# GpSimd delay instruction between ring-slot waits and indirect gathers in the GAT edge phase

A Trainium2 kernel in raw Bass, reviewed for correctness before it was run.

## The reference

~~~python
import numpy as np
import jax
import jax.numpy as jnp
def _softmax(x, axis=-1):
    return jax.nn.softmax(x, axis=axis)
def _gelu(x):
    return jax.nn.gelu(x, approximate=True)
def _silu(x):
    return jax.nn.silu(x)
def _sigmoid(x):
    return jax.nn.sigmoid(x)
def _layernorm(x, axis=-1, eps=1e-05):
    m = jnp.mean(x, axis=axis, keepdims=True)
    v = jnp.var(x, axis=axis, keepdims=True)
    return (x - m) / jnp.sqrt(v + eps)
def _scatter_add(tgt, idx, src, axis=0):
    return tgt.at[idx].add(src)
def _segment_sum(src, seg, n):
    return jax.ops.segment_sum(src, seg, n)
kernel_name = 'mk_gnn_preln_d2_gnn_r8_443d4d'
def setup_inputs(seed: int=0):
    np.random.seed(seed)
    _w = jnp.asarray
    def _rec_inputs():
        import jax
        import jax.numpy as jnp
        _gk = jax.random.key(seed)
        x = -0.0001126 + 1 * jax.random.normal(jax.random.fold_in(_gk, 1), (6250, 256), jnp.float32)
        _s = jax.random.randint(jax.random.fold_in(_gk, 2), (50000,), 0, 6250, jnp.int32)
        _d = jax.random.randint(jax.random.fold_in(_gk, 3), (50000,), 0, 6250, jnp.int32)
        _loop = jnp.arange(6250, dtype=jnp.int32)
        src = jnp.concatenate([_s, _d, _loop])
        dst = jnp.concatenate([_d, _s, _loop])
        _o = jnp.argsort(dst, stable=True)
        src = src[_o]
        dst = dst[_o]
        edge_attr_4 = 0.00117183 + 1.0004 * jax.random.normal(jax.random.fold_in(_gk, 12), (106250, 4), jnp.float32)
        edge_attr_8 = -0.000615933 + 0.999959 * jax.random.normal(jax.random.fold_in(_gk, 13), (106250, 8), jnp.float32)
        node_vec1 = jax.random.uniform(jax.random.fold_in(_gk, 15), (6250, 1), jnp.float32, 0.0, 1)
        return (x, src, dst, edge_attr_4, edge_attr_8, node_vec1)
    x, src, dst, edge_attr_4, edge_attr_8, node_vec1 = _rec_inputs()
    def _L0_gnn_setup():
        import jax, jax.numpy as jnp
        import numpy as np
        import math
        N = 3750
        E = 75000
        MUL = 64
        NES = 8
        FCN = 64
        NUM_NEIGHBORS = 20.0
        SILU_NORM = 1.679
        INV_SQRT3 = 1.0 / math.sqrt(3.0)
        def _split(x):
            return (x[:, :MUL], x[:, MUL:].reshape(-1, MUL, 3))
        key = jax.random.key(seed)
        ks = jax.random.split(key, 16)
        inp = {'node_input': jax.random.normal(ks[0], (N, 4 * MUL), jnp.float32), 'node_attr': jnp.ones((N, 1), jnp.float32), 'edge_src': jax.random.randint(ks[1], (E,), 0, N), 'edge_dst': jax.random.randint(ks[2], (E,), 0, N), 'edge_attr': jax.random.normal(ks[3], (E, 4), jnp.float32), 'edge_scalars': jax.random.normal(ks[4], (E, NES), jnp.float32), 'sc_w0': jax.random.normal(ks[5], (MUL, MUL), jnp.float32), 'sc_w1': jax.random.normal(ks[6], (MUL, MUL), jnp.float32), 'lin1_w0': jax.random.normal(ks[7], (MUL, MUL), jnp.float32), 'lin1_w1': jax.random.normal(ks[8], (MUL, MUL), jnp.float32), 'fc_w1': jax.random.normal(ks[9], (NES, FCN), jnp.float32), 'fc_w2': jax.random.normal(ks[10], (FCN, 4 * MUL), jnp.float32), 'lin2_w00': jax.random.normal(ks[11], (MUL, MUL), jnp.float32), 'lin2_w01': jax.random.normal(ks[12], (MUL, MUL), jnp.float32), 'lin2_w10': jax.random.normal(ks[13], (MUL, MUL), jnp.float32), 'lin2_w11': jax.random.normal(ks[14], (MUL, MUL), jnp.float32)}
        return inp
    _L0_gnn_all = _L0_gnn_setup()
    _L0_gnn_in = {k: v for k, v in _L0_gnn_all.items() if k in ('sc_w0', 'sc_w1', 'lin1_w0', 'lin1_w1', 'fc_w1', 'fc_w2', 'lin2_w00', 'lin2_w01', 'lin2_w10', 'lin2_w11')}
    del _L0_gnn_all
    def _L1_gnn_setup():
        import jax, jax.numpy as jnp
        import numpy as np
        N = 6250
        E = 100000
        IN_C = 256
        HID = 64
        HEADS = 4
        NEG_SLOPE = 0.2
        def _gat_conv(x, W, att_src, att_dst, b, src, dst):
            n = x.shape[0]
            h = (x @ W).reshape(n, HEADS, HID)
            a_s = jnp.einsum('nhc,hc->nh', h, att_src)
            a_d = jnp.einsum('nhc,hc->nh', h, att_dst)
            e = jax.nn.leaky_relu(a_s[src] + a_d[dst], NEG_SLOPE)
            m = jax.ops.segment_max(e, dst, num_segments=n)
            ex = jnp.exp(e - m[dst])
            denom = jax.ops.segment_sum(ex, dst, num_segments=n)
            alpha = ex / denom[dst]
            msg = h[src] * alpha[:, :, None]
            out = jax.ops.segment_sum(msg, dst, num_segments=n)
            return out.reshape(n, HEADS * HID) + b
        key = jax.random.key(seed)
        ks = jax.random.split(key, 12)
        x = jax.random.normal(ks[0], (N, IN_C), dtype=jnp.float32)
        edge_index = jax.random.randint(ks[1], (2, E), 0, N, dtype=jnp.int64)
        s1 = 1.0 / np.sqrt(IN_C)
        W1 = jax.random.normal(ks[2], (IN_C, HEADS * HID), dtype=jnp.float32) * s1
        att_src1 = jax.random.normal(ks[3], (HEADS, HID), dtype=jnp.float32) * 0.1
        att_dst1 = jax.random.normal(ks[4], (HEADS, HID), dtype=jnp.float32) * 0.1
        b1 = jnp.zeros((HEADS * HID,), dtype=jnp.float32)
        s2 = 1.0 / np.sqrt(HEADS * HID)
        W2 = jax.random.normal(ks[5], (HEADS * HID, HEADS * HID), dtype=jnp.float32) * s2
        att_src2 = jax.random.normal(ks[6], (HEADS, HID), dtype=jnp.float32) * 0.1
        att_dst2 = jax.random.normal(ks[7], (HEADS, HID), dtype=jnp.float32) * 0.1
        b2 = jnp.zeros((HEADS * HID,), dtype=jnp.float32)
        return {'x': x, 'edge_index': edge_index, 'W1': W1, 'att_src1': att_src1, 'att_dst1': att_dst1, 'b1': b1, 'W2': W2, 'att_src2': att_src2, 'att_dst2': att_dst2, 'b2': b2}
    _L1_gnn_all = _L1_gnn_setup()
    _L1_gnn_in = {k: v for k, v in _L1_gnn_all.items() if k in ('W1', 'att_src1', 'att_dst1', 'b1', 'W2', 'att_src2', 'att_dst2', 'b2')}
    del _L1_gnn_all
    return {'x': x, 'src': src, 'dst': dst, 'edge_attr_4': edge_attr_4, 'edge_attr_8': edge_attr_8, 'node_vec1': node_vec1, 'L0_gnn_sc_w0': _L0_gnn_in['sc_w0'], 'L0_gnn_sc_w1': _L0_gnn_in['sc_w1'], 'L0_gnn_lin1_w0': _L0_gnn_in['lin1_w0'], 'L0_gnn_lin1_w1': _L0_gnn_in['lin1_w1'], 'L0_gnn_fc_w1': _L0_gnn_in['fc_w1'], 'L0_gnn_fc_w2': _L0_gnn_in['fc_w2'], 'L0_gnn_lin2_w00': _L0_gnn_in['lin2_w00'], 'L0_gnn_lin2_w01': _L0_gnn_in['lin2_w01'], 'L0_gnn_lin2_w10': _L0_gnn_in['lin2_w10'], 'L0_gnn_lin2_w11': _L0_gnn_in['lin2_w11'], 'L1_gnn_W1': _L1_gnn_in['W1'], 'L1_gnn_att_src1': _L1_gnn_in['att_src1'], 'L1_gnn_att_dst1': _L1_gnn_in['att_dst1'], 'L1_gnn_b1': _L1_gnn_in['b1'], 'L1_gnn_W2': _L1_gnn_in['W2'], 'L1_gnn_att_src2': _L1_gnn_in['att_src2'], 'L1_gnn_att_dst2': _L1_gnn_in['att_dst2'], 'L1_gnn_b2': _L1_gnn_in['b2']}
def reference(x, src, dst, edge_attr_4, edge_attr_8, node_vec1, L0_gnn_sc_w0, L0_gnn_sc_w1, L0_gnn_lin1_w0, L0_gnn_lin1_w1, L0_gnn_fc_w1, L0_gnn_fc_w2, L0_gnn_lin2_w00, L0_gnn_lin2_w01, L0_gnn_lin2_w10, L0_gnn_lin2_w11, L1_gnn_W1, L1_gnn_att_src1, L1_gnn_att_dst1, L1_gnn_b1, L1_gnn_W2, L1_gnn_att_src2, L1_gnn_att_dst2, L1_gnn_b2):
    import jax
    import jax.numpy as jnp
    def _L0_gnn_ref(node_input, node_attr, edge_src, edge_dst, edge_attr, edge_scalars, sc_w0, sc_w1, lin1_w0, lin1_w1, fc_w1, fc_w2, lin2_w00, lin2_w01, lin2_w10, lin2_w11):
        import jax, jax.numpy as jnp
        import numpy as np
        import math
        N = 3750
        E = 75000
        MUL = 64
        NES = 8
        FCN = 64
        NUM_NEIGHBORS = 20.0
        SILU_NORM = 1.679
        INV_SQRT3 = 1.0 / math.sqrt(3.0)
        def _split(x):
            return (x[:, :MUL], x[:, MUL:].reshape(-1, MUL, 3))
        n = node_input.shape[0]
        inv_mul = 1.0 / math.sqrt(MUL)
        x0, x1 = _split(node_input)
        a = node_attr
        s0 = x0 @ sc_w0 * a * inv_mul
        s1 = jnp.einsum('nuc,uv->nvc', x1, sc_w1) * a[:, :, None] * inv_mul
        y0 = x0 @ lin1_w0 * a * inv_mul
        y1 = jnp.einsum('nuc,uv->nvc', x1, lin1_w1) * a[:, :, None] * inv_mul
        h = jax.nn.silu(edge_scalars @ fc_w1 * (1.0 / math.sqrt(NES))) * SILU_NORM
        w = h @ fc_w2 * (1.0 / math.sqrt(FCN))
        w_a, w_b, w_c, w_d = (w[:, :MUL], w[:, MUL:2 * MUL], w[:, 2 * MUL:3 * MUL], w[:, 3 * MUL:])
        xg0 = y0[edge_src]
        xg1 = y1[edge_src]
        ea0 = edge_attr[:, :1]
        ea1 = edge_attr[:, 1:4]
        mid0 = w_a * xg0 * ea0
        mid1 = w_b * jnp.einsum('euc,ec->eu', xg1, ea1) * INV_SQRT3
        mid2 = (w_c * xg0)[:, :, None] * ea1[:, None, :]
        mid3 = (w_d * ea0)[:, :, None] * xg1
        mids = jnp.concatenate([mid0, mid1, mid2.reshape(-1, 3 * MUL), mid3.reshape(-1, 3 * MUL)], axis=1)
        agg = jax.ops.segment_sum(mids, edge_dst, num_segments=n)
        agg = agg * (1.0 / math.sqrt(NUM_NEIGHBORS))
        z0a = agg[:, :MUL]
        z0b = agg[:, MUL:2 * MUL]
        z1a = agg[:, 2 * MUL:5 * MUL].reshape(n, MUL, 3)
        z1b = agg[:, 5 * MUL:].reshape(n, MUL, 3)
        inv2 = 1.0 / math.sqrt(2 * MUL)
        o0 = (z0a @ lin2_w00 + z0b @ lin2_w01) * a * inv2
        o1 = (jnp.einsum('nuc,uv->nvc', z1a, lin2_w10) + jnp.einsum('nuc,uv->nvc', z1b, lin2_w11)) * a[:, :, None] * inv2
        c_s = math.sin(math.pi / 8.0)
        c_x = math.cos(math.pi / 8.0)
        out0 = c_s * s0 + c_x * o0
        out1 = c_s * s1 + c_x * o1
        return jnp.concatenate([out0, out1.reshape(n, 3 * MUL)], axis=1)
    def _L1_gnn_ref(x, edge_index, W1, att_src1, att_dst1, b1, W2, att_src2, att_dst2, b2):
        import jax, jax.numpy as jnp
        import numpy as np
        N = 6250
        E = 100000
        IN_C = 256
        HID = 64
        HEADS = 4
        NEG_SLOPE = 0.2
        def _gat_conv(x, W, att_src, att_dst, b, src, dst):
            n = x.shape[0]
            h = (x @ W).reshape(n, HEADS, HID)
            a_s = jnp.einsum('nhc,hc->nh', h, att_src)
            a_d = jnp.einsum('nhc,hc->nh', h, att_dst)
            e = jax.nn.leaky_relu(a_s[src] + a_d[dst], NEG_SLOPE)
            m = jax.ops.segment_max(e, dst, num_segments=n)
            ex = jnp.exp(e - m[dst])
            denom = jax.ops.segment_sum(ex, dst, num_segments=n)
            alpha = ex / denom[dst]
            msg = h[src] * alpha[:, :, None]
            out = jax.ops.segment_sum(msg, dst, num_segments=n)
            return out.reshape(n, HEADS * HID) + b
        loop = jnp.arange(N, dtype=edge_index.dtype)
        src = jnp.concatenate([edge_index[0], loop])
        dst = jnp.concatenate([edge_index[1], loop])
        h = _gat_conv(x, W1, att_src1, att_dst1, b1, src, dst)
        h = jax.nn.elu(h)
        h = _gat_conv(h, W2, att_src2, att_dst2, b2, src, dst)
        h = jax.nn.elu(h)
        return h
    edge_index = jnp.stack([src, dst])
    h = jnp.maximum(_layernorm(x, axis=-1), 0.0)
    x = x + _L0_gnn_ref(h, node_vec1, src, dst, edge_attr_4, edge_attr_8, L0_gnn_sc_w0, L0_gnn_sc_w1, L0_gnn_lin1_w0, L0_gnn_lin1_w1, L0_gnn_fc_w1, L0_gnn_fc_w2, L0_gnn_lin2_w00, L0_gnn_lin2_w01, L0_gnn_lin2_w10, L0_gnn_lin2_w11)
    h = jnp.maximum(_layernorm(x, axis=-1), 0.0)
    x = x + _L1_gnn_ref(h, edge_index, L1_gnn_W1, L1_gnn_att_src1, L1_gnn_att_dst1, L1_gnn_b1, L1_gnn_W2, L1_gnn_att_src2, L1_gnn_att_dst2, L1_gnn_b2)
    return x
_drawn_inputs = setup_inputs
def setup_inputs(seed=0):
    import zlib
    import numpy as np
    out = dict(_drawn_inputs(seed))
    spreads = {'L1_gnn_b1': (0.0, 0.1), 'L1_gnn_b2': (0.0, 0.1)}
    factors = {'L1_gnn_att_src1': 2.81,
     'L1_gnn_att_dst1': 8.0,
     'L1_gnn_att_src2': 8.0,
     'L1_gnn_att_dst2': 29.743}
    for name, (base, spread) in spreads.items():
        noise = np.random.default_rng([zlib.crc32(name.encode()), seed]).standard_normal(out[name].shape)
        drawn = base * np.exp(spread * noise) if base else spread * noise
        out[name] = jnp.asarray(drawn.astype(out[name].dtype))
    for name, factor in factors.items():
        out[name] = (out[name] * factor).astype(out[name].dtype)
    return out
~~~

## The kernel before

This version passed the check below.

Parts that the change does not touch are left out, as marked.

~~~python
import math
from contextlib import ExitStack
import concourse.bass as bass
from concourse import mybir
F32 = mybir.dt.float32
I32 = mybir.dt.int32
BF16 = mybir.dt.bfloat16
ALU = mybir.AluOpType
ACT = mybir.ActivationFunctionType
AX = mybir.AxisListType
P = 128
NODES, EDGES, FEAT = 6250, 106250, 256
MUL, HEADS, HID = 64, 4, 64
BLOCKS = -(-NODES // P)
TILES = -(-EDGES // P)
PAIRS = -(-TILES // 2)
STEPS = PAIRS + BLOCKS - 1
SLOTS = 2 * STEPS
CHUNKS = -(-TILES // P)
ROWS = CHUNKS * P
SLOT_CHUNKS = -(-SLOTS // P)
SLOT_COLS = SLOT_CHUNKS * P
GROUP = 16
GROUPS = SLOTS // GROUP
HEAD = HID + 1
SUMS = HEADS * HEAD
ROW = SUMS + HEADS
RING = 8
SCORED = 32
SCORED_GROUPS = SLOTS // SCORED
STEPS_IN = SCORED // 2
HALF = SCORED // 2
SELS = 4
PARTS = 3
BIG = 1e30
assert BLOCKS % 7 == 0 and SLOTS % (2 * GROUP) == 0 and TILES < ROWS and SLOTS % SCORED == 0
IN_SCALE = 1.0 / math.sqrt(MUL)
AGG_SCALE = (1.679 / math.sqrt(64)) / math.sqrt(20.0) / math.sqrt(2 * MUL) * math.cos(math.pi / 8.0)
SELF_SCALE = math.sin(math.pi / 8.0)
# ... lines 40 to 84 left out
def build(nc, a, out):
    ctx = ExitStack()
    with ctx:
        names = {}
        def sb(name, shape, dt=F32):
            return ctx.enter_context(nc.sbuf_tensor(name, shape, dt))
        def sem(name):
            names[name] = names.get(name, 0) + 1
            held = s.phase.enter_context(nc.semaphore(f"{name}_{names[name]}"))
            s.phase_sems.append(held)
            return held
        def dram(name, shape, dt=F32):
            return nc.dram_tensor(name, shape, dt, kind="Internal").ap()
# ... lines 98 to 101 left out
        def swdge(name, n, counts):
            if name not in s.sent:
                s.sent[name] = [[ctx.enter_context(nc.semaphore(f"{name}{i}")), 0] for i in range(n)]
# ... lines 105 to 109 left out
        s.passed = ctx.enter_context(nc.semaphore("waits_passed"))
# ... lines 111 to 149 left out
        s.ps = ctx.enter_context(nc.psum_tensor("ps", [P, 8, 512], F32))
# ... lines 151 to 170 left out
def setup(nc, s, a):
# ... lines 172 to 222 left out
    with nc.Block() as block:
# ... lines 224 to 266 left out
        def _(dve):
# ... lines 268 to 339 left out
            A, B, C, D, E, F = (base6[q8, n, :] for n in range(6))
# ... lines 341 to 522 left out
def conv_edges(nc, s, a):
# ... lines 524 to 528 left out
    PAIRED = SLOTS // 2
    QUADS = PAIRED // 2
# ... lines 531 to 688 left out
                messages(pair)
            for pair in range(PAIRED):
                if pair + 2 < PAIRED:
                    messages(pair + 2)
                if pair + 3 < PAIRED:
                    select(pair + 3)
                if pair:
                    add(pair - 1)
            add(PAIRED - 1)
def conv_out(nc, s, a):
    wt, wz, ld_ok, t_ok, t_sb, mm_ok, x_ok, dv, w_ok = (s.sem(n) for n in
        ("weights", "weights_zero", "res_loaded", "t_ok", "t_sb", "mm_ok", "x_ok", "dve_step", "w_ok"))
    loaded = [s.sem("res_loaded") for _ in range(2)]
    res = s.work[:, 0:512].rearrange("p (u f) -> p u f", u=2)
    zT = s.work[:, 512:1536].rearrange("p (u q n) -> p u q n", u=2, q=4)
    aout = s.work[:, 1536:1536 + BLOCKS]
    zb = s.work[:, 2048:3072].rearrange("p (u f) -> p u f", u=2)
    zc, kept = s.sem("z_copied"), s.sem("kept")
    w = s.wk[:, 0:1024].rearrange("p (q f) -> p q f", q=4)
    parts = [("lin2_w00", 0), ("lin2_w11", 1), ("lin2_w11", 2), ("lin2_w11", 3),
             ("lin2_w10", 1), ("lin2_w10", 2), ("lin2_w10", 3), ("lin2_w01", 0)]
    with nc.Block() as block:
        @block.sync
        def _(sp):
            sp.wait_ge(wz, 1)
            for n, (name, o) in enumerate(parts):
                sp.dma_start(w[n % 2 * 64:n % 2 * 64 + 64, n // 2, o * MUL:(o + 1) * MUL], a[name]).then_inc(wt, 16)
            def tile(k, u):
                if not peeled(k, 2):
                    sp.wait_ge(x_ok, k - 1)
                sp.dma_start(res[:, u, :], s.res_rows[bass.ds(k * P, P), :]).then_inc(loaded[u], 16)
                if not peeled(k, 2):
                    keep(k - 2)
            def keep(k):
                sp.dma_start(s.res_rows[bass.ds(k * P, P), :], s.xr[:, bass.ds(k, 1), :].rearrange("p o f -> p (o f)")).then_inc(kept, 16)
            run_tiles(sp, BLOCKS, 2, tile)
            for k in range(BLOCKS - 2, BLOCKS):
                sp.wait_ge(x_ok, k + 1)
                keep(k)
            sp.wait_ge(kept, 16 * BLOCKS)
        @block.tensor
        def _(pe):
            pe.wait_ge(w_ok, 1)
            def transpose(k, u):
                pe.wait_ge(zc, k + 1)
                if not peeled(k, 2):
                    pe.wait_ge(t_sb, k - 1)
                for q in range(4):
                    last = nc.tensor.transpose(s.ps[:, u, q * P:(q + 1) * P], zb[:, u, q * P:(q + 1) * P], s.ident[:, :])
                last.then_inc(t_ok, 1)
            def multiply(k, u):
                pe.wait_ge(t_sb, k + 1)
                if not peeled(k, 2):
                    pe.wait_ge(x_ok, k - 1)
                for q in range(4):
                    last = nc.tensor.matmul(s.ps[:, 2 + u, 0:FEAT], zT[:, u, q, :], w[:, q, :], start=(q == 0), stop=(q == 3))
                last.then_inc(mm_ok, 1)
            run_ahead(pe, BLOCKS, transpose, multiply)
        @block.scalar
        def _(act):
            def tile(k, u):
                if not peeled(k, 2):
                    act.wait_ge(t_ok, k - 1)
                nc.scalar.activation(zb[:, u, :], s.z[:, bass.ds(k * 512, 512)], ACT.Copy).then_inc(zc, 1)
            run_tiles(act, BLOCKS, 2, tile)
        @block.vector
        def _(dve):
            v = nc.vector
            step = Chain(dve, dv)
            v.memset(s.wk[:, 0:1024], 0.0).then_inc(wz, 1)
            step(v.tensor_scalar(aout, s.acol[:, :], AGG_SCALE, None, ALU.mult))
            dve.wait_ge(wt, 16 * 8)
            v.tensor_scalar(w[64:128, 3, 0:MUL], w[64:128, 3, 0:MUL], 1.0 / math.sqrt(3.0), None, ALU.mult).then_inc(w_ok, 1)
            def copy_t(k, u):
                dve.wait_ge(t_ok, k + 1)
                if not peeled(k, 2):
                    dve.wait_ge(mm_ok, k - 1)
                v.tensor_copy(zT[:, u, :, :].rearrange("p q n -> p (q n)"), s.ps[:, u, :]).then_inc(t_sb, 1)
            def tile(k, u):
                dve.wait_ge(mm_ok, k + 1)
                dve.wait_ge(loaded[u], (k - u) * 8 + 16)
                sc = aout[:, bass.ds(k, 1)]
                row = s.xr[:, bass.ds(k, 1), :].rearrange("p o f -> p (o f)")
                ps = s.ps[:, 2 + u, 0:FEAT]
                dve.wait_ge(zc, k + 1)
                v.scalar_tensor_tensor(row[:, 0:MUL], ps[:, 0:MUL], sc, res[:, u, 0:MUL], ALU.mult, ALU.add)
                v.scalar_tensor_tensor(row[:, MUL:].rearrange("p (u c) -> p c u", c=3), ps[:, MUL:].rearrange("p (c u) -> p c u", c=3), sc,
                                       res[:, u, MUL:].rearrange("p (u c) -> p c u", c=3), ALU.mult, ALU.add).then_inc(x_ok, 1)
            run_ahead(dve, BLOCKS, copy_t, tile)
def gat_nodes(nc, s, a):
    names = "wt prep_t prep_sb prep_mm prep_ok in_ok t_ok t_sb mm_ok mm_used dve_step one_ok att_z"
    q = {n: s.sem(n) for n in names.split()}
    stored = [s.sem("h_stored") for _ in range(2)]
    wk = s.work
    hc = wk[:, 0:512].rearrange("p (u f) -> p u f", u=2)
    hT = wk[:, 512:1024].rearrange("p (u h n) -> p u h n", u=2, h=2)
    hrow = wk[:, 1024:1024 + 2 * ROW].rearrange("p (u f) -> p u f", u=2)
    w = attention_weights(nc, s, a, "1", q, wk[:, 3072:3584], s.wk[:, 0:544])
    def widths(u):
        return [(s.ps[:, 2 + u, 0:264], [(h, w.all[:, h, :]) for h in range(2)])]
    pe_tile, copy_t = project(nc, s, lambda u: hc[:, u, :], q["in_ok"], None, widths, q["t_ok"], q["t_sb"], q["mm_ok"], q["mm_used"], hT)
    with nc.Block() as block:
        @block.sync
        def _(sp):
            w.load(sp)
            def store(k, u):
                sp.wait_ge(q["mm_used"], k + 1)
                sp.dma_start(s.h_rows[0][bass.ds(k * P, P), :], hrow[:, u, :]).then_inc(stored[u], 16)
            run_tiles(sp, BLOCKS, 2, store)
            for u in range(2):
                sp.wait_ge(stored[u], 16 * ((BLOCKS + 1 - u) // 2))
        @block.scalar
        def _(act):
            def tile(k, u):
                if not peeled(k, 2):
                    act.wait_ge(q["t_ok"], k - 1)
                normed(nc, s, hc[:, u, :], k, False).then_inc(q["in_ok"], 1)
            run_tiles(act, BLOCKS, 2, tile)
        @block.tensor
        def _(pe):
            w.multiply(pe)
            transpose, multiply = pe_tile(pe)
            run_ahead(pe, BLOCKS, transpose, multiply)
        @block.vector
        def _(dve):
            v = nc.vector
            step = Chain(dve, q["dve_step"])
            step(v.memset(hrow, 1.0))
            w.place(dve)
            def evacuate(k, u):
                dve.wait_ge(q["mm_ok"], k + 1)
                if not peeled(k, 2):
                    dve.wait_ge(stored[u], (k - u) * 8)
                ps = s.ps[:, 2 + u, :]
                v.tensor_copy(hrow[:, u, 0:SUMS].rearrange("p (h f) -> p h f", h=HEADS)[:, :, 0:HID],
                              ps[:, 0:FEAT].rearrange("p (h f) -> p h f", h=HEADS))
                v.tensor_copy(hrow[:, u, SUMS:ROW], ps[:, FEAT:FEAT + HEADS])
                v.tensor_copy(s.asd[:, bass.ds(k, 1), :].rearrange("p o h -> p (o h)"), ps[:, FEAT:FEAT + 8]).then_inc(q["mm_used"], 1)
            run_ahead(dve, BLOCKS, lambda k, u: copy_t(dve, k, u), evacuate)
class attention_weights:
    def __init__(self, nc, s, a, name, q, wT, room):
        self.nc, self.s, self.a, self.name, self.q = nc, s, a, name, q
        self.wT = wT.rearrange("p (i o) -> p i o", i=2)
        self.all = room[:, 0:528].rearrange("p (h f) -> p h f", h=2)
        self.att = room[:, 528:544].rearrange("p (h f) -> p h f", h=2)
        self.att_flat = room[:, 528:544]
    def load(self, sp):
        q, a, nc = self.q, self.a, self.nc
        sp.dma_start(self.all[:, :, 0:FEAT], a["W" + self.name].rearrange("(h p) f -> p h f", p=P)).then_inc(q["wt"], 16)
        sp.wait_ge(q["att_z"], 1)
        with nc.allow_non_contiguous_dma(reason="512 words, once"):
            for n, kind in enumerate(("src", "dst")):
                for h in range(HEADS):
                    sp.dma_start(self.att[h % 2 * 64:h % 2 * 64 + 64, h // 2, n * 4 + h:n * 4 + h + 1],
                                 a[f"att_{kind}{self.name}"][h:h + 1, :].rearrange("o c -> c o")).then_inc(q["wt"], 16)
    def multiply(self, pe):
        q, s, nc = self.q, self.s, self.nc
        pe.wait_ge(q["wt"], 16 * 9)
        for i in range(2):
            for o in range(2):
                last = nc.tensor.transpose(s.ps[:, 4, (o * 2 + i) * P:(o * 2 + i + 1) * P], self.all[:, i, o * P:(o + 1) * P], s.ident[:, :])
        last.then_inc(q["prep_t"], 1)
        pe.wait_ge(q["prep_sb"], 1)
        for i in range(2):
            for o in range(2):
                last = nc.tensor.matmul(s.ps[:, 5, i * 8:i * 8 + 8], self.wT[:, o, i * P:(i + 1) * P], self.att[:, o, :], start=(o == 0), stop=(o == 1))
        last.then_inc(q["prep_mm"], 1)
        pe.wait_ge(q["prep_ok"], 1)
    def place(self, dve):
        q, s, v = self.q, self.s, self.nc.vector
        v.memset(self.att_flat, 0.0).then_inc(q["att_z"], 1)
        dve.wait_ge(q["prep_t"], 1)
        v.tensor_copy(self.wT.rearrange("p i o -> p (i o)"), s.ps[:, 4, :]).then_inc(q["prep_sb"], 1)
        dve.wait_ge(q["prep_mm"], 1)
        v.tensor_copy(self.all[:, :, FEAT:FEAT + 8], s.ps[:, 5, 0:16].rearrange("p (h f) -> p h f", h=2)).then_inc(q["prep_ok"], 1)
def gat_edges(nc, s, h_rows):
    idx_ok, parts_ok, hot_ok, look_ok, own_ok, asc_ok, tr_ok, scan_ok, max_ok, maxT_ok = (s.sem(n) for n in
        ("idx_ok", "parts_ok", "hot_ok", "look_ok", "own_ok", "asc_ok", "tr_ok", "scan_ok", "max_ok", "maxT_ok"))
    diff_ok, ex_ok, tail_ok, fall_ok, f_ok, f1_ok, scale_ok, factor_ok, zero_ok = (s.sem(n) for n in
        ("diff_ok", "ex_ok", "tail_ok", "fall_ok", "f_ok", "f1_ok", "scale_ok", "factor_ok", "zero_ok"))
    abs_ok, sel_ok, msg_ok, agg_ok, z_ok, dv, up_ok = (s.sem(n) for n in
        ("abs_ok", "sel_ok", "msg_ok", "agg_ok", "z_ok", "dve_step", "up_ok"))
    seg_in, lin_in, lo_in = ([s.sem(n) for _ in range(2)] for n in ("seg_in", "lin_in", "lo_in"))
    turns = [(SCORED_GROUPS + 1 - u) // 2 for u in range(2)]
    got = s.swdge("got_h", 2, [t * SCORED * 16 for t in turns])
    ring = s.big_ring
    o = [0]
    def part(n, dt=F32):
        v = s.aux[:, o[0]:o[0] + n]
        o[0] += n
        return v if dt is F32 else v.bitcast(dt)
    sel = part(SELS * 2 * P).rearrange("p (b k n) -> p b k n", b=SELS, k=2)
    away = part(2 * 2 * P).rearrange("p (b k n) -> p b k n", b=2, k=2)
    hot = part(HALF * P, BF16).rearrange("p (u e) -> p u e", u=2)
    lo_bc = part(HALF * P, BF16).rearrange("p (u e) -> p u e", u=2)
    seg = part(2 * 4 * P).rearrange("p (u t e) -> p u t e", u=2, t=4)
    parts = part(BLOCKS * 8 * PARTS // 2, BF16).rearrange("p (k q n) -> p k q n", q=PARTS, n=8)
    parts_flat = parts.rearrange("p k q n -> p (k q n)")
    rest = part(BLOCKS * 8).rearrange("p (k n) -> p k n", n=8)
    wide = part(BLOCKS * 8).rearrange("p (k n) -> p k n", n=8)
    x3 = part(3 * P).rearrange("p (t n) -> p t n", t=3)
    w3 = part(3 * P).rearrange("p (t n) -> p t n", t=3)
    ad, seg_m, seg_max, diff, rise = (part(P) for _ in range(5))
    runs = part(2 * P).rearrange("p (t n) -> p t n", t=2)
    run_f, run_b = runs[:, 0, :], runs[:, 1, :]
    ex = part(2 * P).rearrange("p (u n) -> p u n", u=2)
    factor = part(HEADS)
    lin = part(2 * 6 * SCORED).rearrange("p (u t n) -> p u t n", u=2, t=6)
    ends, lines, linesT = (part(2 * SCORED).rearrange("p (t n) -> p t n", t=2) for _ in range(3))
    chain_f, chain_b = (part(SCORED) for _ in range(2))
    prev, fresh = part(1), part(1)
    fall, f1, fe = (part(HEADS)[0:1, :] for _ in range(3))
    assert o[0] <= BLOCKS * FEAT
    heads = lambda t: t.rearrange("p (h s) -> p h s", h=HEADS)
    at0 = lambda t: heads(t)[:, :, 0]
    ps = s.ps
    bank = [0, 1, 6, 7]
    looked = ps[:, 2, 0:256].rearrange("p (q s) -> p q s", s=SCORED)
    scT, scale_ps, max_ps, row_ps = ps[:, 3, 0:P], ps[:, 4, 0:HEADS], ps[:, 5, 0:P], ps[0:1, 5, P:2 * P]
    ADDS = STEPS_IN + 1
    CHAINED = 13
    last_group = SCORED_GROUPS - 1
    with nc.Block() as block:
        @block.gpsimd
        def _(pool):
            def gather(g, u):
                pool_wait(pool, s, idx_ok, g + 1)
                for n in range(SCORED):
                    if n % 2 == 0 and not peeled(g, 2):
                        pool_wait(pool, s, agg_ok, (g - 2) * STEPS_IN + n // 2 + 1)
                    pool.indirect_dma_start(out=ring[:, u * SCORED + n, :], out_offset=None, in_=h_rows,
                                            in_offset=bass.IndirectOffsetOnAxis(ap=s.idx[:, u, n:n + 1], axis=0)).then_inc(got[u][0], 16)
            run_all(SCORED_GROUPS, 2, gather)
        @block.sync
        def _(sp):
            lo_lines = s.lo_rows.rearrange("(t k) e -> t (k e)", k=HALF)
            def load(g, u):
                for i in range(2):
                    if not (isinstance(g, int) and g == 0):
                        sp.wait_ge(hot_ok, (g - 1) * 2 + i + 1)
                    sp.dma_start(lo_bc[:, i, :], lo_lines[bass.ds(g * 2 + i, 1), :].broadcast_to([P, HALF * P])).then_inc(lo_in[i], 16)
                if not peeled(g, 2):
                    sp.wait_ge(max_ok, g - 1)
                for h in range(HEADS):
                    sp.dma_start(seg[h * SCORED:(h + 1) * SCORED, u, :, :].rearrange("p t e -> p (t e)"),
                                 s.seg_rows[bass.ds(g * SCORED, SCORED), :]).then_inc(seg_in[u], 16)
                if not peeled(g, 2):
                    sp.wait_ge(f1_ok, g - 1)
                sp.dma_start(lin[:, u, :, :].rearrange("p t n -> p (t n)"), s.line_rows[bass.ds(g, 1), :].broadcast_to([P, 6 * SCORED])).then_inc(lin_in[u], 16)
            run_all(SCORED_GROUPS, 2, load)
        @block.scalar
        def _(act):
            def stage(g, u):
                nc.scalar.activation(s.idx[:, u, :], s.src_x[:, bass.ds(g * SCORED, SCORED)], ACT.Copy).then_inc(idx_ok, 1)
            def own(g, u):
                act.wait_ge(look_ok, (g + 1) * STEPS_IN)
                nc.scalar.activation(x3[:, 2, :], ps[:, 2, 0:P], ACT.Copy)
                nc.scalar.activation(ad, ps[:, 2, P:2 * P], ACT.Copy).then_inc(own_ok, 1)
            def source(g, u, more):
                act.wait_ge(got[u][0], ((g - u) * 8 + 16) * SCORED + got[u][1])
                if not (isinstance(g, int) and g == 0):
                    act.wait_ge(fall_ok, g)
                nc.scalar.activation(heads(x3[:, 1, :]), ring[:, u * SCORED:(u + 1) * SCORED, SUMS:ROW].rearrange("p s h -> p h s"), ACT.Copy).then_inc(asc_ok, 1)
                if more:
                    stage(g + 2, u)
            def exps(g, u):
                act.wait_ge(diff_ok, g + 1)
                if not peeled(g, 2):
                    act.wait_ge(msg_ok, (g - 1) * STEPS_IN)
                nc.scalar.activation(ex[:, u, :], diff, ACT.Exp).then_inc(ex_ok, 1)
            def falls(g, u):
                act.wait_ge(fall_ok, g + 1)
                nc.scalar.activation(fe, fall, ACT.Exp).then_inc(f_ok, 1)
            def distance(g, q):
                pair = g * STEPS_IN + q
                if not (isinstance(g, int) and g == 0 and q < 2):
                    act.wait_ge(sel_ok, pair - 1)
                for k in range(2):
                    last = nc.scalar.activation(away[:, q % 2, k, :], s.iota[:, :], ACT.Abs, scale=-1.0, bias=s.dst_x[:, bass.ds(pair * 2 + k, 1)])
                last.then_inc(abs_ok, 1)
            def select(g, q):
                pair = g * STEPS_IN + q
                act.wait_ge(abs_ok, pair + 1)
                if not (isinstance(g, int) and g == 0 and q < SELS):
                    act.wait_ge(agg_ok, pair - SELS + 1)
                nc.scalar.activation(sel[:, q % SELS, :, :].rearrange("p k n -> p (k n)"),
                                     away[:, q % 2, :, :].rearrange("p k n -> p (k n)"), ACT.Relu, scale=-1.0, bias=1.0).then_inc(sel_ok, 1)
            def ahead(g, q, n):
                return (g, q + n) if q + n < STEPS_IN else (g + 1, q + n - STEPS_IN)
            def group(g, u, final=False, more=True):
                for q in range(STEPS_IN):
                    if not (final and q + 4 >= STEPS_IN):
                        distance(*ahead(g, q, 4))
                    if not (final and q + 3 >= STEPS_IN):
                        select(*ahead(g, q, 3))
                    if not final:
                        if q == 7:
                            source(g + 1, 1 - u, more)
                        if q == 10:
                            own(g + 1, 1 - u)
                        if q == 13:
                            exps(g + 1, 1 - u)
                            falls(g + 1, 1 - u)
            stage(0, 0)
            stage(1, 1)
            for q in range(4):
                distance(0, q)
                if q:
                    select(0, q - 1)
            own(0, 0)
            source(0, 0, True)
            exps(0, 0)
            falls(0, 0)
            run_all(last_group - 2, 2, group)
            group(last_group - 2, (last_group - 2) % 2, more=True)
            group(last_group - 1, (last_group - 1) % 2, more=False)
            group(last_group, last_group % 2, final=True)
        @block.tensor
        def _(pe):
            t = nc.tensor
            pe.wait_ge(parts_ok, 1)
            def look_up(g, u, q):
                pair = g * STEPS_IN + q
                i = q // (HALF // 2)
                block = pe.value_load(s.blk[0:1, bass.ds(pair * 2, 1)], min_val=0, max_val=BLOCKS - 1)
                pe.wait_ge(hot_ok, g * 2 + i + 1)
                if q == 0 and not (isinstance(g, int) and g == 0):
                    pe.wait_ge(own_ok, g)
                for k in range(2):
                    n = 2 * q + k
                    e = n % HALF * P
                    for w in range(PARTS):
                        last = t.matmul(looked[:, :, n], hot[:, i, e:e + P], parts_flat[:, bass.ds(block * (8 * PARTS) + 8 * w, 8)],
                                        start=(w == 0), stop=(w == PARTS - 1), skip_group_check=True)
                last.then_inc(look_ok, 1)
            def source(g):
                pe.wait_ge(asc_ok, g + 1)
                if not (isinstance(g, int) and g == 0):
                    pe.wait_ge(scan_ok, g)
                t.transpose(scT, x3[:, 1, :], s.ident[:, :]).then_inc(tr_ok, 1)
            def maxima(g):
                pe.wait_ge(max_ok, g + 1)
                if not (isinstance(g, int) and g == 0):
                    pe.wait_ge(fall_ok, g)
                t.transpose(max_ps, seg_max, s.ident[:, :])
                t.transpose(row_ps, linesT[:, 0, 0:1], s.ident[:, :]).then_inc(maxT_ok, 1)
            def scale(g):
                pe.wait_ge(f1_ok, g + 1)
                pe.wait_ge(sel_ok, g * STEPS_IN + 1)
                t.matmul(scale_ps, sel[0:1, 0, 0, :], f1, start=True, stop=True).then_inc(scale_ok, 1)
            def collect(g, u, q):
                pair = g * STEPS_IN + q
                pe.wait_ge(msg_ok, pair + 1)
                pe.wait_ge(sel_ok, pair + 1)
                if not (isinstance(g, int) and g == 0 and q < 4):
                    pe.wait_ge(z_ok, g * ADDS + 1 + q - 3 if q >= 4 else (g - 1) * ADDS + 1 + q - 3 + STEPS_IN)
                for k in range(2):
                    last = t.matmul(ps[:, bank[q % 4], 0:ROW], sel[:, q % SELS, k, :], ring[:, u * SCORED + 2 * q + k, :], start=(k == 0), stop=(k == 1))
                last.then_inc(agg_ok, 1)
            def group(g, u, final=False):
                scale(g)
                for q in range(STEPS_IN):
                    if not final and q == 8:
                        source(g + 1)
                    if not final and q == 11:
                        maxima(g + 1)
                    collect(g, u, q)
                    if not final:
                        if 0 <= q - 1 < STEPS_IN // 2:
                            look_up(g + 1, 1 - u, 2 * (q - 1))
                            look_up(g + 1, 1 - u, 2 * (q - 1) + 1)
            for q in range(STEPS_IN):
                look_up(0, 0, q)
            source(0)
            maxima(0)
            run_all(last_group, 2, group)
            group(last_group, last_group % 2, True)
        @block.vector
        def _(dve):
            v = nc.vector
            step = Chain(dve, up_ok)
            chain = Chain(dve, dv, CHAINED)
            def one_hot(g, i):
                dve.wait_ge(lo_in[i], g * 16 + 16)
                if not (isinstance(g, int) and g == 0):
                    dve.wait_ge(look_ok, (g - 1) * STEPS_IN + (i + 1) * (STEPS_IN // 2))
                v.tensor_scalar(hot[:, i, :], lo_bc[:, i, :], s.p_f[:, :], None, ALU.is_equal).then_inc(hot_ok, 1)
            def scans(g, u):
                chain.begin(g)
                dve.wait_ge(seg_in[u], (g - u) * 32 + 64)
                dve.wait_ge(tr_ok, g + 1)
                v.tensor_tensor_scan(run_f[:, ::-1], seg[:, u, 0, :], scT, -BIG, ALU.add, ALU.max).then_inc(scan_ok, 1)
                dve.wait_ge(scan_ok, g + 1)
                chain(v.tensor_tensor_scan(run_b[:, ::-1], seg[:, u, 1, ::-1], run_f, -BIG, ALU.add, ALU.max))
            def carry(g, u):
                A, B, C, D, E = (lin[:, u, n, :] for n in range(5))
                first, back = ends[:, 0, :], ends[:, 1, :]
                dve.wait_ge(lin_in[u], (g - u) * 8 + 16)
                v.tensor_tensor(lines[:, 0, 0:1], prev, C[:, 0:1], ALU.add)
                v.tensor_tensor(fresh, prev, E[:, 0:1], ALU.add)
                chain(v.transpose(ends, runs[:, :, 0:SCORED]))
                v.tensor_tensor(first[:, 0:1], first[:, 0:1], fresh, ALU.max)
                chain(v.tensor_tensor_scan(chain_b[:, ::-1], B[:, ::-1], back[:, ::-1], -BIG, ALU.add, ALU.max))
                v.tensor_tensor(lines[:, 1, 0:SCORED - 1], chain_b[:, 1:SCORED], D[:, 0:SCORED - 1], ALU.add)
                chain(v.tensor_tensor_scan(chain_f, A, first, -BIG, ALU.add, ALU.max))
                v.tensor_copy(prev, chain_f[:, SCORED - 1:SCORED])
                chain(v.tensor_tensor(lines[:, 0, 1:SCORED], chain_f[:, 0:SCORED - 1], C[:, 1:SCORED], ALU.add))
                if not (isinstance(g, int) and g == 0):
                    dve.wait_ge(maxT_ok, g)
                chain(v.transpose(linesT, lines))
            def maxima(g, u):
                chain(v.scalar_tensor_tensor(seg_m, seg[:, u, 2, :], linesT[:, 0, 0:1], run_b, ALU.add, ALU.max))
                v.scalar_tensor_tensor(seg_max, seg[:, u, 3, :], linesT[:, 1, 0:1], seg_m, ALU.add, ALU.max).then_inc(max_ok, 1)
            def edges(g, u):
                dve.wait_ge(maxT_ok, g + 1)
                dve.wait_ge(own_ok, g + 1)
                dve.wait_ge(asc_ok, g + 1)
                chain(v.tensor_tensor(x3[:, 0, :], max_ps, x3[:, 2, :], ALU.max))
                chain(v.tensor_tensor(w3, x3, ad.unsqueeze(1).broadcast_to([P, 3, P]), ALU.add))
                flat = w3.rearrange("p t n -> p (t n)")
                chain(v.scalar_tensor_tensor(flat, flat, 0.2, flat, ALU.mult, ALU.max))
                if not (isinstance(g, int) and g == 0):
                    dve.wait_ge(ex_ok, g)
                v.tensor_tensor(diff, w3[:, 1, :], w3[:, 0, :], ALU.subtract).then_inc(diff_ok, 1)
                v.tensor_tensor(rise, w3[:, 0, :], w3[:, 2, :], ALU.subtract)
                chain(v.tensor_tensor(fall, at0(row_ps), at0(x3[0:1, 2, :]), ALU.max))
                ends = s.last_x[:, bass.ds(g * SCORED, SCORED)].unsqueeze(1).broadcast_to([P, HEADS, SCORED])
                v.tensor_tensor(ring[:, u * SCORED:(u + 1) * SCORED, SUMS:ROW].rearrange("p s h -> p h s"), heads(rise), ends, ALU.mult).then_inc(tail_ok, 1)
                chain(v.tensor_tensor(fall, fall, at0(ad[0:1, :]), ALU.add))
                chain(v.scalar_tensor_tensor(fall, fall, 0.2, fall, ALU.mult, ALU.max))
                v.tensor_tensor(fall, fall, at0(w3[0:1, 0, :]), ALU.subtract).then_inc(fall_ok, 1)
# ... lines 1120 to 1199 left out
def gat_between(nc, s, a):
    names = "wt prep_t prep_sb prep_mm prep_ok att_z own_exp shared bias_ok own_t t_ok x_mul x_ok neg_ok exp_ok in_ok tr_ok tr_sb mm_ok mm_used one_ok hrow_ok"
    q = {n: s.sem(n) for n in names.split()}
    B = 8
# ... lines 1204 to 1317 left out
def gat_out(nc, s, a, out):
    names = "own_exp shared bias_ok own_t t_ok x_mul x_ok neg_ok exp_ok elu_ok out_ok"
    q = {n: s.sem(n) for n in names.split()}
    B = 8
# ... lines 1322 to 1402 left out
def kernel(**inputs):
# ... lines 1404 to 1435 left out
    a = {n: nc.dram_tensor("in_" + n, v.shape, mybir.dt.from_np(v.dtype), kind="ExternalInput").ap() for n, v in arrays.items()}
    out = nc.dram_tensor("out", (NODES, FEAT), F32, kind="ExternalOutput").ap()
# ... lines 1438 to 1441 left out
~~~

## The change

The edge phase gathers source rows into a two-half ring with indirect DMAs issued from GpSimd. Each pair of slots is reused only after the aggregating matmul of two groups earlier has signalled `agg_ok`. The change reserves 64 scratch columns called `pause` and has GpSimd clear them after each such wait. This leaves a short gap between the wait passing and the gather that overwrites the slots, and the computed values stay the same.

~~~diff
--- before.py
+++ after.py
@@ -885,8 +885,9 @@
     parts = part(BLOCKS * 8 * PARTS // 2, BF16).rearrange("p (k q n) -> p k q n", q=PARTS, n=8)
     parts_flat = parts.rearrange("p k q n -> p (k q n)")
     rest = part(BLOCKS * 8).rearrange("p (k n) -> p k n", n=8)
     wide = part(BLOCKS * 8).rearrange("p (k n) -> p k n", n=8)
+    pause = part(64)
     x3 = part(3 * P).rearrange("p (t n) -> p t n", t=3)
     w3 = part(3 * P).rearrange("p (t n) -> p t n", t=3)
     ad, seg_m, seg_max, diff, rise = (part(P) for _ in range(5))
     runs = part(2 * P).rearrange("p (t n) -> p t n", t=2)
@@ -915,8 +916,9 @@
                 pool_wait(pool, s, idx_ok, g + 1)
                 for n in range(SCORED):
                     if n % 2 == 0 and not peeled(g, 2):
                         pool_wait(pool, s, agg_ok, (g - 2) * STEPS_IN + n // 2 + 1)
+                        pool.memset(pause, 0.0)
                     pool.indirect_dma_start(out=ring[:, u * SCORED + n, :], out_offset=None, in_=h_rows,
                                             in_offset=bass.IndirectOffsetOnAxis(ap=s.idx[:, u, n:n + 1], axis=0)).then_inc(got[u][0], 16)
             run_all(SCORED_GROUPS, 2, gather)
         @block.sync
~~~

## The check

The check is the build for the chip, then a run in the instruction-level simulator with its race detector on. The run must end, and the outputs must be finite and agree with the reference within bounds. The ways it can end:

A. it passes
B. a data race: two accesses to the same memory (SBUF, PSUM or DRAM) that nothing orders, a PSUM bank conflict among them
C. a semaphore race: a wait that different increments can meet, or an increment or clear that is not ordered with a wait and can change what the wait sees
D. deadlock or hang: instructions wait on each other for ever, whether the build finds the cycle, the simulator stops, or the run times out
E. NaN or inf turns up in an output or on the way
F. wrong values: finite, but they differ from the reference by more than the check allows
G. a read of memory that was never written or still holds another tile's data, or an access out of bounds
H. the build refuses the kernel: no space, an operand or instruction that the hardware rules do not allow, or a check of the builder such as low-precision accumulation
I. the chip stops the program with an error

## The review, before the run

**Space and layout.** `part` allocates from `s.aux`, guarded by `assert o[0] <= BLOCKS * FEAT`, which is 49 × 256 = 12544.
- The parts up to `wide` end at 8028 words, so `pause` takes 8028 to 8092.
- The last part then ends at 10670, inside the limit.
- Everything is a whole number of fp32 words, so the 64-word shift keeps alignment.
- `parts`, `hot` and `lo_bc` lie before the insertion and do not move.
- All later views are built from the same counter, so none overlaps `pause`.

**Operand legality.** The memset is an fp32 SBUF write on GpSimd over 128 partitions, with no PSUM operand. `pause` is a plain 2-D slice. Nothing reads it, so stale or unwritten data cannot leak into an output.

**Ring reuse.** `pool_wait(pool, s, agg_ok, (g - 2) * STEPS_IN + n // 2 + 1)` still precedes both gathers of the pair. The memset comes after the wait and before the DMA in the same queue, so it cannot let a gather go earlier. The gathers' `got[u]` increments are unchanged at 32 × 16 per group.

**Semaphore counts and progress.** The memset has no wait and no increment, so no threshold changes. SLOTS is 928 and SCORED_GROUPS is 29, so 27 groups × 16 = 432 memsets run per call. Each one ends by itself, so no cycle is added and the run is only slower.

**Other engines.** No other engine touches `pause` in this phase. The next phase reuses `s.aux` only after the Block ends, whose barrier is not shown. The last memset signals nobody, so that handover rests on the barrier waiting for engine completion.

**Least trusted place: `pool.memset(pause, 0.0)` against itself.** Every memset writes the same 128 × 64 words.
- In group 2 the first memset comes at n = 0 and the next at n = 2.
- Between them stand two indirect DMA issues and a `pool_wait` on `agg_ok` for a pair of group 0.
- That `agg_ok` value comes from matmuls over rows gathered two groups earlier, so it says nothing about the completion of the n = 0 memset.
- The memset carries no `then_inc`. The DMA's `got[u]` increment reports that the row landed, and Pool does not wait on it here.
- The second write to `pause` therefore has only program order behind it. `pool_wait` may also do something with `s.passed`, but its body is not shown.

On the chip this overlap looks harmless. The Trainium skill's "GPSIMD Engine Reference" says each Q7 core serves its own 16 partitions, and its warning about consecutive Pool instructions concerns reads of another core's partitions. It also says completion does not hold back the next Pool instruction, so a checker that needs a semaphore edge finds none.

The surrounding code behaves as if same-engine hazards need a semaphore.
- In `distance`, ScalarE executes `act.wait_ge(sel_ok, pair - 1)` only to keep its own write of `away[:, q % 2]` behind its own earlier read in `select`. That is a pure same-engine write-after-read.
- VectorE puts nearly every dependent step through `chain`.
- `step(v.memset(hrow, 1.0))` guards a later same-engine overwrite.

Every other repeated write visible outside PE accumulation has a semaphore path, and this one has none. A detector that demands completion of the first write before the second starts would report a write-after-write on `pause` at the second memset. A `then_inc` with a wait before the next memset would close it.

The forecast fails if the detector accepts in-order writes from one engine, or if `pool_wait` drains Pool.

**Numerics.** Unchanged.

Chances: A 0.39, B 0.54, C 0.01, D 0.02, E 0.005, F 0.01, G 0.01, H 0.01, I 0.005.

Forecast: B

## The result

The version failed with a data race.

~~~text
RaceCondition: Single-core race (core 0)
WRITE(z) without proper synchronization with prior op WRITE(z) which is Pool instruction #1028, but this WRITE is only synchronized with Pool instructions through #963.
Prior Instruction I-38943 :  PL Memset wait:S[agg_ok_2]>=1 out=[dt.float32@z_set+8028:[[25480, 128], [1, 64]]] mode=Const constant=0 
Current Instruction I-38951 :  PL Memset wait:S[agg_ok_2]>=2 out=[dt.float32@z_set+8028:[[25480, 128], [1, 64]]] mode=Const constant=0 
~~~

## The repair

A later version passed the same check. Against the failing version:

~~~diff
--- before.py
+++ after.py
@@ -860,20 +860,20 @@
         dve.wait_ge(q["prep_t"], 1)
         v.tensor_copy(self.wT.rearrange("p i o -> p (i o)"), s.ps[:, 4, :]).then_inc(q["prep_sb"], 1)
         dve.wait_ge(q["prep_mm"], 1)
         v.tensor_copy(self.all[:, :, FEAT:FEAT + 8], s.ps[:, 5, 0:16].rearrange("p (h f) -> p h f", h=2)).then_inc(q["prep_ok"], 1)
 def gat_edges(nc, s, h_rows):
     idx_ok, parts_ok, hot_ok, look_ok, own_ok, asc_ok, tr_ok, scan_ok, max_ok, maxT_ok = (s.sem(n) for n in
         ("idx_ok", "parts_ok", "hot_ok", "look_ok", "own_ok", "asc_ok", "tr_ok", "scan_ok", "max_ok", "maxT_ok"))
     diff_ok, ex_ok, tail_ok, fall_ok, f_ok, f1_ok, scale_ok, factor_ok, zero_ok = (s.sem(n) for n in
         ("diff_ok", "ex_ok", "tail_ok", "fall_ok", "f_ok", "f1_ok", "scale_ok", "factor_ok", "zero_ok"))
-    abs_ok, sel_ok, msg_ok, agg_ok, z_ok, dv, up_ok = (s.sem(n) for n in
-        ("abs_ok", "sel_ok", "msg_ok", "agg_ok", "z_ok", "dve_step", "up_ok"))
+    abs_ok, sel_ok, msg_ok, agg_ok, z_ok, dv, up_ok, paused = (s.sem(n) for n in
+        ("abs_ok", "sel_ok", "msg_ok", "agg_ok", "z_ok", "dve_step", "up_ok", "paused"))
     seg_in, lin_in, lo_in = ([s.sem(n) for _ in range(2)] for n in ("seg_in", "lin_in", "lo_in"))
     turns = [(SCORED_GROUPS + 1 - u) // 2 for u in range(2)]
     got = s.swdge("got_h", 2, [t * SCORED * 16 for t in turns])
     ring = s.big_ring
     o = [0]
     def part(n, dt=F32):
         v = s.aux[:, o[0]:o[0] + n]
         o[0] += n
         return v if dt is F32 else v.bitcast(dt)
@@ -911,19 +911,22 @@
     last_group = SCORED_GROUPS - 1
     with nc.Block() as block:
         @block.gpsimd
         def _(pool):
             def gather(g, u):
                 pool_wait(pool, s, idx_ok, g + 1)
                 for n in range(SCORED):
                     if n % 2 == 0 and not peeled(g, 2):
                         pool_wait(pool, s, agg_ok, (g - 2) * STEPS_IN + n // 2 + 1)
-                        pool.memset(pause, 0.0)
+                        turn = (g - 2) * STEPS_IN + n // 2
+                        if turn:
+                            pool.wait_ge(paused, turn)
+                        pool.memset(pause, 0.0).then_inc(paused, 1)
                     pool.indirect_dma_start(out=ring[:, u * SCORED + n, :], out_offset=None, in_=h_rows,
                                             in_offset=bass.IndirectOffsetOnAxis(ap=s.idx[:, u, n:n + 1], axis=0)).then_inc(got[u][0], 16)
             run_all(SCORED_GROUPS, 2, gather)
         @block.sync
         def _(sp):
             lo_lines = s.lo_rows.rearrange("(t k) e -> t (k e)", k=HALF)
             def load(g, u):
                 for i in range(2):
                     if not (isinstance(g, int) and g == 0):
~~~

## Which parts matter

Each of these was run through the same check:

- only the part of the repair at lines 869 to 870 (from `abs_ok, sel_ok, msg_ok, agg_ok, z_ok, dv, up_ok = (s.sem(n) for n in`) of the failing version: failed with a data race, as before

## Why

The fault is the single added line `pool.memset(pause, 0.0)` in `gather`. It writes the same 64 columns of `s.aux` each time it runs. It raises no semaphore, and no wait shown before a memset covers the completion of the memset just before it.

The two instructions in the message can be counted out. Groups 0 and 1 are peeled, so the first memset belongs to group 2 at n = 0. Its wait value is (2 − 2) × 16 + 0 + 1 = 1. The second is group 2 at n = 2, with value 2. The tool prints exactly these: `wait:S[agg_ok_2]>=1` and `wait:S[agg_ok_2]>=2`. Both are at `z_set+8028` with `[1, 64]`, which is `pause` after the 8028 words of the parts before it.

The one wait that the message prints on the second memset is `agg_ok` at 2. That value is raised by the aggregating matmul for pair 1 of group 0. The matmul stands behind the gathers of group 0, because ScalarE's `source` waits on `got[u][0]` for the full group.

So the edge reaches back to Pool work issued long before the first memset. The message has the second memset "only synchronized ... through #963", while the first memset is #1028. The numbering is not explained, but the direction agrees: the known point lies before the write to be ordered.

The gathers between the two memsets do not help. They raise `got[u]`, and Pool waits on no completion of theirs before the next memset. Program order on Pool was not accepted as an order between these two writes.

The repair has two parts. Lines 869 to 870 only create the semaphore `paused`. Run alone, they fail with the same race, so they are needed only because the other lines use the name.

The cure is in `gather`. `.then_inc(paused, 1)` makes each memset report its completion, and `pool.wait_ge(paused, turn)` holds the next one back. `turn` is (g − 2) × 16 + n // 2, the number of memsets issued before this one. At group 2, n = 2 it is 1, so the second write waits for the first. The last, at group 28, n = 30, waits for 26 × 16 + 15 = 431 of 432. The first needs no wait, and `if turn:` can skip it.

This is a real ordering edge and does not hide the write from the checker. The delay remains and becomes slightly stricter, since Pool now waits for the previous memset to complete.

The increment without the wait was not run. Dropping both the memset and `pause` would return to the version before, which passed. Giving each memset its own columns was not run either.

`agg_ok_2` is the second semaphore made under that name. It belongs to the first call of `gat_edges`. The body of `pool_wait` is not printed. The message shows only that the `agg_ok` wait ended up on the memset itself.

## On a chip

Harm on a chip from this overlap is unlikely, so here the checker objects to a missing edge and not to a wrong value: by the code, every memset writes the same 0.0 and nothing reads `pause`. The Trainium skill's "GPSIMD Engine Reference" adds that each Q7 core handles its own 16 partitions and moves to the next instruction once its own share is done, and that its hazard is a read of partitions another core wrote, which does not occur here. No chip run is shown.

## The review in hindsight

The review forecast B and named the pair the tool reported: the group 2 memset at n = 0 against the one at n = 2. The deciding step was asking what `agg_ok` proves. It concluded that the value "says nothing about the completion of the n = 0 memset", because it comes from rows gathered two groups earlier.

The second deciding step was reading the checker's strictness from the surrounding code. In `distance`, ScalarE waits on its own `sel_ok` for a same-engine hazard.

The computed address 8028 matches the message, and the suggested fix, a `then_inc` with a wait before the next memset, is the repair that passed. The doubt about `pool_wait` was fair, since its body is left out. No real flaw stands out.

## What to carry to other kernels

A scratch write whose value nobody uses is still a write: when it repeated on the same bytes, this check wanted a completion edge between one write and the next, though both were GpSimd instructions in program order. When adding an instruction behind an existing wait, ask which earlier instructions that wait proves finished; a wait for work of two groups ago does not cover the instruction issued a moment before. Declaring the semaphore alone left the race in place; the version that passed raises it on the write and waits for the count of earlier writes.
